# A change to a kernel

A Trainium2 kernel in Tile. Each change is traced through the code before it is run; then its result is given, and at the end why.

## The inputs

From the reference program:

~~~python
kernel_name = 'mk_seq_preln_d1_jaxref_r8_1a4176'
_drawn_inputs = setup_inputs
def setup_inputs(seed: int=0):
    np.random.seed(seed)
    _w = jnp.asarray
    def _L0_attn_setup():
        import jax, jax.numpy as jnp
        import numpy as np
        NUM_HEADS = 8
        MAXLEN = 256
        NEG = -4294967295.0
        def silu(x):
            return x * jax.nn.sigmoid(x)
        key = jax.random.key(seed)
        ks = jax.random.split(key, 6)
        B, S, D = (4, 256, 128)
        std = 0.02
        return {'x': jax.random.normal(ks[0], (B, S, D), jnp.float32), 'Wq': jax.random.normal(ks[1], (D, D), jnp.float32) * std, 'Wk': jax.random.normal(ks[2], (D, D), jnp.float32) * std, 'Wv': jax.random.normal(ks[3], (D, D), jnp.float32) * std, 'Wu': jax.random.normal(ks[4], (D, D), jnp.float32) * std, 'rel_bias': jax.random.normal(ks[5], (2 * MAXLEN - 1, NUM_HEADS), jnp.float32) * std}
    _L0_attn_in = _L0_attn_setup()
    def _L0_ffn_setup():
        import jax, jax.numpy as jnp
        import numpy as np
        D_MODEL = 128
        HIDDEN = 512
        NUM_EXPERTS = 8
        TOP_K = 2
        key = jax.random.key(seed)
        k_x, k_g, k_in, k_out = jax.random.split(key, 4)
        bound_in = 1.0 / HIDDEN
        bound_out = 1.0 / D_MODEL
        x = jax.random.normal(k_x, (2, 256, D_MODEL), dtype=jnp.float32)
        w_gate = jax.random.uniform(k_g, (NUM_EXPERTS, D_MODEL), dtype=jnp.float32, minval=-D_MODEL ** (-0.5), maxval=D_MODEL ** (-0.5))
        w_in = jax.random.uniform(k_in, (NUM_EXPERTS, HIDDEN, D_MODEL), dtype=jnp.float32, minval=-bound_in, maxval=bound_in)
        w_out = jax.random.uniform(k_out, (NUM_EXPERTS, D_MODEL, HIDDEN), dtype=jnp.float32, minval=-bound_out, maxval=bound_out)
        return {'x': x, 'w_gate': w_gate, 'w_in': w_in, 'w_out': w_out}
    _L0_ffn_in = _L0_ffn_setup()
    _d = {'L0_attn_x': _L0_attn_in['x'], 'L0_attn_Wq': _L0_attn_in['Wq'], 'L0_attn_Wk': _L0_attn_in['Wk'], 'L0_attn_Wv': _L0_attn_in['Wv'], 'L0_attn_Wu': _L0_attn_in['Wu'], 'L0_attn_rel_bias': _L0_attn_in['rel_bias'], 'L0_ffn_w_gate': _L0_ffn_in['w_gate'], 'L0_ffn_w_in': _L0_ffn_in['w_in'], 'L0_ffn_w_out': _L0_ffn_in['w_out']}
    _x0 = _d['L0_attn_x']
    _d['L0_attn_x'] = jax.random.normal(jax.random.fold_in(jax.random.key(seed), 1), (4, 1024, 128), dtype=_x0.dtype)
    del _x0
    return _d
def setup_inputs(seed=0):
    import zlib
    import numpy as np
    out = dict(_drawn_inputs(seed))
    spreads = {}
    factors = {'L0_attn_Wq': 8.0,
     'L0_attn_Wk': 8.0,
     'L0_attn_Wv': 8.0,
     'L0_attn_Wu': 8.0,
     'L0_attn_rel_bias': 8.0,
     'L0_ffn_w_gate': 200.0,
     'L0_ffn_w_in': 200.0,
     'L0_ffn_w_out': 200.0}
    for name, (base, spread) in spreads.items():
        noise = np.random.default_rng([zlib.crc32(name.encode()), seed]).standard_normal(out[name].shape)
        drawn = base * np.exp(spread * noise) if base else spread * noise
        out[name] = jnp.asarray(drawn.astype(out[name].dtype))
    for name, factor in factors.items():
        out[name] = (out[name] * factor).astype(out[name].dtype)
    return out
~~~

## The kernel

This version passes the check below.

~~~python
from contextlib import ExitStack
import concourse.bass as bass
import concourse.tile as tile
from concourse import mybir
from concourse.masks import make_identity
from concourse._compat import with_exitstack
F32 = mybir.dt.float32
BF16 = mybir.dt.bfloat16
AF = mybir.ActivationFunctionType
ALU = mybir.AluOpType
AX = mybir.AxisListType
PSUM = bass.MemoryType.PSUM
DRAM = bass.MemoryType.DRAM
P = 128
H = 8
HD = 16
NQ = 4
MAXLEN = 256
NEAR = 384
TAB = 512
SB = 512
TPB = SB // P
E = 8
HID = 512
EPS = 1e-5
NEG = -4294967295.0
SCALE = 1.0 / HD**0.5
OFF = -3.0e38
EULER = 2.718281828459045
@with_exitstack
def preln_silu_attention_moe(
    ctx: ExitStack,
    tc: tile.TileContext,
    x: bass.AP,
    wq: bass.AP,
    wk: bass.AP,
    wv: bass.AP,
    wu: bass.AP,
    rel_biasT: bass.AP,
    w_gateT: bass.AP,
    w_in: bass.AP,
    w_outT: bass.AP,
    out: bass.AP,
):
    nc = tc.nc
    B, S, D = x.shape
    NR = rel_biasT.shape[1]
    NT = S // P
    NB = S // SB
    NC = HID // P
    cpool = ctx.enter_context(tc.tile_pool(name="cpool", bufs=1))
    xpool = ctx.enter_context(tc.tile_pool(name="xpool", bufs=B))
    bpool = ctx.enter_context(tc.tile_pool(name="bpool", bufs=2))
    wpool = ctx.enter_context(tc.tile_pool(name="wpool", bufs=3))
    spool = ctx.enter_context(tc.tile_pool(name="spool", bufs=2))
    wload = ctx.enter_context(tc.tile_pool(name="wload", bufs=2))
    dpool = ctx.enter_context(tc.tile_pool(name="dram", bufs=1, space=DRAM))
    ps_s = ctx.enter_context(tc.tile_pool(name="ps_s", bufs=1, space=PSUM))
    ps_a = ctx.enter_context(tc.tile_pool(name="ps_a", bufs=1, space=PSUM))
    ps_m = ctx.enter_context(tc.tile_pool(name="ps_m", bufs=3, space=PSUM))
    def misc():
        return ps_m.tile([P, SB], F32, tag="misc", name="misc")
    xs = [xpool.tile([P, NT, D], F32, tag="x", name=f"x{b}") for b in range(B)]
    def load_x(b, blk):
        t0 = blk * TPB
        nc.sync.dma_start(
            xs[b][:, t0 : t0 + TPB, :],
            x[b, blk * SB : (blk + 1) * SB, :].rearrange("(i p) d -> p i d", p=P),
        )
    NPAD = MAXLEN - 1 + TAB
    rb = cpool.tile([H, NPAD], F32, tag="rb", name="rb")
    nc.sync.dma_start(rb[:, NPAD - NR :], rel_biasT)
    load_x(0, 0)
    wcat = cpool.tile([P, 4, D], F32, tag="wcat", name="wcat")
    for i, w in ((1, wk), (0, wq), (2, wv), (3, wu)):
        nc.scalar.dma_start(wcat[:, i, :], w)
    nc.vector.tensor_copy(
        rb[:, : NPAD - NR], rb[:, NPAD - NR : NPAD - NR + 1].to_broadcast([H, NPAD - NR])
    )
    ext = dpool.tile([H, NPAD], F32, tag="ext", name="ext")
    nc.sync.dma_start(ext[:, :], rb)
    load_x(0, 1)
    near = cpool.tile([P, 2, NQ, TAB], F32, tag="near", name="near")
    for par in range(2):
        nc.sync.dma_start(
            near[:, par, :, :],
            bass.AP(
                ext.tensor, ext.offset + par * NPAD, [[1, P], [2 * NPAD, NQ], [1, TAB]]
            ),
        )
    cfar = cpool.tile([P, H], F32, tag="cfar", name="cfar")
    nc.scalar.dma_start(
        cfar, bass.AP(rel_biasT.tensor, rel_biasT.offset, [[0, P], [NR, H]])
    )
    def near_of(k0, par, d0, n):
        a = near[:, par, k0, TAB - 1 - d0 : TAB - d0]
        return bass.AP(a.tensor, a.offset, [list(a.ap[0]), [TAB, 2], [-1, n]])
    wgT = cpool.tile([P, E], F32, tag="wgT", name="wgT")
    nc.scalar.dma_start(wgT, w_gateT)
    experts_in = []
    for e0 in range(0, E, 2):
        if e0 in (0, 4):
            load_x(1, e0 // 4)
        both = []
        for tag, w in (("w_in", w_in), ("w_out", w_outT)):
            t = wload.tile([P, 2, NC, D], F32, tag=tag, name=f"{tag}_{e0}")
            nc.sync.dma_start(t, w[e0 : e0 + 2].rearrange("e (c p) d -> p e c d", p=P))
            both.append(t)
        experts_in.append(both)
    for n in range(2 * NB, B * NB):
        load_x(n // NB, n % NB)
    ident = cpool.tile([P, P], F32, tag="ident", name="ident")
    make_identity(nc, ident)
    mhalf = cpool.tile([P, TPB], F32, tag="mhalf", name="mhalf")
    nc.gpsimd.memset(mhalf, -0.5)
    wk2 = cpool.tile([P, 2, D], F32, tag="wk2", name="wk2")
    nc.vector.memset(wk2, 0.0)
    for par in range(2):
        nc.vector.tensor_copy(
            wk2[:, par, :].rearrange("p (k q c) -> p k q c", k=NQ, q=2)[:, :, par, :],
            wcat[:, 1, :].rearrange("p (k q c) -> p k q c", k=NQ, q=2)[:, :, par, :],
        )
    vps = [cpool.tile([P, NT, 2, NQ, 2, HD], F32, tag=f"vp{i}", name=f"vp{i}") for i in range(2)]
    euler = cpool.tile([P, TPB], F32, tag="euler", name="euler")
    ones8 = cpool.tile([P, H], BF16, tag="ones8", name="ones8")
    rank = cpool.tile([P, TPB, E], F32, tag="rank", name="rank")
    def constants():
        nc.vector.memset(vps[0], 0.0)
        nc.vector.tensor_scalar(cfar, cfar, SCALE, None, ALU.mult)
        nc.gpsimd.memset(ones8, 1.0)
        nc.gpsimd.affine_select(
            out=ones8, in_=ones8, compare_op=ALU.is_ge, fill=0.0,
            base=0, pattern=[[-HD, H]], channel_multiplier=1,
        )
        nc.gpsimd.affine_select(
            out=ones8, in_=ones8, compare_op=ALU.is_ge, fill=0.0,
            base=HD - 1, pattern=[[HD, H]], channel_multiplier=-1,
        )
        for par in range(2):
            diag = near[:, par, :, TAB - P :]
            nc.gpsimd.affine_select(
                out=diag, in_=diag, compare_op=ALU.is_ge, fill=NEG,
                base=P - 1, pattern=[[0, NQ], [-1, P]], channel_multiplier=-1,
            )
        nc.gpsimd.memset(euler, EULER)
        nc.gpsimd.iota(
            rank, pattern=[[0, TPB], [-1, E]], base=E, channel_multiplier=0,
            allow_small_or_imprecise_dtypes=True,
        )
        nc.vector.memset(vps[1], 0.0)
    wfold = cpool.tile([P, E, D], F32, tag="wfold", name="wfold")
    LATER = True
    def fold():
        for e0, both in zip(range(0, E, 2), experts_in):
            for e in range(2):
                yield 0.9, not LATER
                pt = misc()
                for c in range(NC):
                    nc.tensor.matmul(
                        pt[:, :D], both[0][:, e, c, :], both[1][:, e, c, :],
                        start=(c == 0), stop=(c == NC - 1),
                    )
                nc.scalar.copy(wfold[:, e0 + e, :], pt[:, :D])
    def layernorm_T(src, dst, copy):
        yield 0.0, LATER
        st = spool.tile([P, TPB, 3], F32, tag="st", name="st")
        for i in range(0, TPB, 2):
            nc.vector.bn_stats(
                st[:, i : i + 2, :].rearrange("p i s -> p (i s)"),
                src[:, i : i + 2, :].rearrange("p i d -> p d i"),
            )
        rs = spool.tile([P, TPB], F32, tag="rs", name="rs")
        nc.vector.tensor_scalar(rs, st[:, :, 2], 1.0 / D, EPS, ALU.mult, ALU.add)
        nm = spool.tile([P, TPB], F32, tag="nm", name="nm")
        nc.vector.tensor_scalar(nm, st[:, :, 1], -1.0, None, ALU.mult)
        rstd = spool.tile([P, TPB], F32, tag="rstd", name="rstd")
        nc.gpsimd.tensor_tensor(rstd, rs, mhalf, ALU.pow)
        xn = spool.tile([P, TPB, D], F32, tag="xn", name="xn")
        for i in range(TPB):
            nc.gpsimd.tensor_scalar(
                xn[:, i, :], src[:, i, :], nm[:, i : i + 1], rstd[:, i : i + 1],
                ALU.add, ALU.mult,
            )
        yield 0.0, LATER
        yield 0.45, LATER
        pt = misc()
        for i in range(TPB):
            nc.tensor.transpose(pt[:, i * P : (i + 1) * P], xn[:, i, :], ident)
        copy(dst, pt)
    batches = {}
    def prepare(b, blk):
        if blk == 0:
            batches[b] = {
                "qT": bpool.tile([P, S], F32, tag="qT", name=f"qT{b}"),
                "kT": bpool.tile([P, 2, S], F32, tag="kT", name=f"kT{b}"),
                "vu": bpool.tile([P, NT, 2 * D], F32, tag="vu", name=f"vu{b}"),
                "x2": bpool.tile([P, NT, D], F32, tag="x2", name=f"x2{b}"),
                "vp": vps[b % 2],
            }
        qT, kT, vu, vp = (batches[b][n] for n in ("qT", "kT", "vu", "vp"))
        t0 = blk * TPB
        s0 = blk * SB
        xnT = spool.tile([P, SB], F32, tag="xnT", name="xnT")
        yield from layernorm_T(xs[b][:, t0 : t0 + TPB, :], xnT, nc.scalar.copy)
        for par in range(2):
            yield 0.86, par == 0
            pt = misc()
            nc.tensor.matmul(pt, wk2[:, par, :], xnT, start=True, stop=True)
            nc.scalar.activation(kT[:, par, s0 : s0 + SB], pt, AF.Silu)
        yield 0.86, not LATER
        pt = misc()
        nc.tensor.matmul(pt, wcat[:, 0, :], xnT, start=True, stop=True)
        nc.scalar.activation(qT[:, s0 : s0 + SB], pt, AF.Silu)
        nz = spool.tile([P, 2, SB], BF16, tag="nz", name="nz")
        nc.vector.tensor_scalar(nz, kT[:, :, s0 : s0 + SB], 0.0, None, ALU.not_equal)
        for i0 in range(0, TPB, 2):
            yield 0.9, i0 == 0
            pt = misc()
            for i in range(i0, i0 + 2):
                nc.tensor.matmul(
                    pt[:, (i - i0) * 2 * D : (i - i0 + 1) * 2 * D],
                    xnT[:, i * P : (i + 1) * P],
                    wcat[:, 2:, :].rearrange("p w d -> p (w d)"),
                    start=True, stop=True,
                )
            nc.scalar.activation(
                vu[:, t0 + i0 : t0 + i0 + 2, :].rearrange("p i d -> p (i d)"), pt, AF.Silu
            )
        yield 0.6, LATER
        pt = misc()
        for i in range(TPB):
            for par in range(2):
                nc.tensor.matmul(
                    pt[:, i * H : (i + 1) * H], nz[:, par, i * P : (i + 1) * P], ones8,
                    start=(par == 0), stop=(par == 1),
                )
        kmask = spool.tile([P, TPB, H], F32, tag="kmask", name="kmask")
        nc.vector.tensor_scalar(
            kmask.rearrange("p i h -> p (i h)"), pt[:, : TPB * H], 0.0, None, ALU.not_equal
        )
        for par in range(2):
            nc.gpsimd.tensor_tensor(
                vp[:, t0 : t0 + TPB, par, :, par, :],
                vu[:, t0 : t0 + TPB, :D].rearrange("p i (k q c) -> p i k q c", k=NQ, q=2)[
                    :, :, :, par, :
                ],
                kmask.rearrange("p i (k q) -> p i k q", q=2)[:, :, :, par]
                .unsqueeze(3)
                .to_broadcast([P, TPB, NQ, HD]),
                ALU.mult,
            )
    def attend(b, blk):
        qT, kT, vp = (batches[b][n] for n in ("qT", "kT", "vp"))
        q0 = blk * SB
        acc = ps_a.tile([P, SB], F32, tag="av", name="av")
        batches[b]["acc", blk] = acc
        jd = blk * TPB
        units = []
        for par in range(2):
            units += [[(par, j)] for j in range(jd + 1)]
            units.append([(par, jd + 1), (par, jd + 3)])
        units.append([(0, jd + 2), (1, jd + 2)])
        last = units[-1][-1]
        def scores(unit):
            ps = ps_s.tile([P, NQ, SB], F32, tag="sc", name="sc")
            w = wpool.tile([P, NQ, SB], F32, tag="w", name="w")
            parts = []
            c = 0
            for par, j in unit:
                lo = max(q0, j * P)
                n = q0 + SB - lo
                d0 = lo - j * P
                for k in range(NQ):
                    nc.tensor.matmul(
                        ps[:, k, c : c + n],
                        kT[k * 32 : (k + 1) * 32, par, j * P : (j + 1) * P],
                        qT[k * 32 : (k + 1) * 32, lo : lo + n],
                        start=True, stop=True,
                    )
                nn = n if d0 == 0 else max(0, min(n, NEAR - d0))
                parts.append((par, j, c, n, d0, nn))
                c += n
            for k0 in range(0, NQ, 2):
                c1 = 0
                for par, j, c, n, d0, nn in parts:
                    if nn:
                        nc.vector.tensor_tensor(
                            w[:, k0 : k0 + 2, c : c + nn],
                            ps[:, k0 : k0 + 2, c : c + nn],
                            near_of(k0, par, d0, nn),
                            ALU.add,
                        )
                        c1 = c + nn
                if c1:
                    nc.scalar.activation(
                        w[:, k0 : k0 + 2, :c1], w[:, k0 : k0 + 2, :c1], AF.Silu, scale=SCALE
                    )
                for par, j, c, n, d0, nn in parts:
                    if nn < n:
                        for k in range(k0, k0 + 2):
                            h = 2 * k + par
                            nc.scalar.activation(
                                w[:, k, c + nn : c + n], ps[:, k, c + nn : c + n], AF.Silu,
                                bias=cfar[:, h : h + 1], scale=SCALE,
                            )
            return parts, w
        def weigh(parts, w):
            for par, j, c, n, _, _ in parts:
                for k in range(NQ):
                    nc.tensor.matmul(
                        acc[k * 32 : (k + 1) * 32, SB - n :],
                        vp[:, j, par, k, :, :].rearrange("p q c -> p (q c)"),
                        w[:, k, c : c + n],
                        start=((par, j) == (0, 0)), stop=((par, j) == last),
                    )
        return units, scores, weigh
    def finish(b, blk, then):
        vu, x2, acc = (batches[b][n] for n in ("vu", "x2", ("acc", blk)))
        t0 = blk * TPB
        yield 0.0, not LATER
        av_sb = spool.tile([P, SB], F32, tag="av_sb", name="av_sb")
        nc.scalar.copy(av_sb, acc)
        yield 0.45, LATER
        pt = misc()
        for i in range(TPB):
            nc.tensor.transpose(pt[:, i * P : (i + 1) * P], av_sb[:, i * P : (i + 1) * P], ident)
        at = spool.tile([P, TPB, D], F32, tag="at", name="at")
        nc.vector.tensor_tensor(
            at, pt.rearrange("p (i d) -> p i d", d=D), vu[:, t0 : t0 + TPB, D:], ALU.mult
        )
        nc.gpsimd.tensor_tensor(
            x2[:, t0 : t0 + TPB, :], at, xs[b][:, t0 : t0 + TPB, :], ALU.add
        )
        after.add(then)
    def experts(b, blk):
        x2 = batches[b]["x2"]
        t0 = blk * TPB
        xT = spool.tile([P, SB], F32, tag="x2T", name="x2T")
        yield from layernorm_T(x2[:, t0 : t0 + TPB, :], xT, nc.vector.tensor_copy)
        yield 0.9, LATER
        pt = misc()
        for i in range(TPB):
            nc.tensor.matmul(
                pt[:, i * E : (i + 1) * E], xT[:, i * P : (i + 1) * P], wgT,
                start=True, stop=True,
            )
        lg = spool.tile([P, TPB, E], F32, tag="lg", name="lg")
        nc.vector.tensor_copy(lg.rearrange("p i e -> p (i e)"), pt[:, : TPB * E])
        def small(tag):
            return spool.tile([P, TPB], F32, tag=tag, name=tag)
        def eight(tag):
            return spool.tile([P, TPB, E], F32, tag=tag, name=tag)
        def wide(t):
            return t.unsqueeze(2).to_broadcast([P, TPB, E])
        def first_of_largest(v, k):
            m = small(f"m{k}")
            nc.vector.tensor_reduce(m, v, AX.X, ALU.max)
            oh = eight(f"oh{k}")
            nc.vector.tensor_tensor(oh, v, wide(m), ALU.is_equal)
            nc.vector.tensor_tensor(oh, oh, rank, ALU.mult)
            top = small(f"top{k}")
            nc.vector.tensor_reduce(top, oh, AX.X, ALU.max)
            nc.vector.tensor_tensor(oh, oh, wide(top), ALU.is_equal)
            return m, oh
        yield 0.0, LATER
        m1, oh1 = first_of_largest(lg, 1)
        yield 0.0, LATER
        rest = eight("rest")
        nc.vector.scalar_tensor_tensor(rest, oh1, OFF, lg, ALU.mult, ALU.add)
        m2, oh2 = first_of_largest(rest, 2)
        d = small("d")
        nc.vector.tensor_tensor(d, m2, m1, ALU.subtract)
        ex = small("ex")
        nc.gpsimd.tensor_tensor(ex, euler, d, ALU.pow)
        yield 0.0, LATER
        yield 0.0, LATER
        den = small("den")
        nc.vector.tensor_scalar(den, ex, 1.0, None, ALU.add)
        g1 = small("g1")
        nc.vector.reciprocal(g1, den)
        g2 = small("g2")
        nc.vector.tensor_tensor(g2, ex, g1, ALU.mult)
        nc.vector.tensor_tensor(oh1, oh1, wide(g1), ALU.mult)
        nc.vector.tensor_tensor(oh2, oh2, wide(g2), ALU.mult)
        gates = eight("gates")
        nc.vector.tensor_tensor(gates, oh1, oh2, ALU.add)
        EH = SB // D
        y = spool.tile([P, TPB, D], F32, tag="y", name="y")
        for i in range(TPB):
            gy = spool.tile([P, E, D], F32, tag="gy", name="gy")
            for e0 in range(0, E, EH):
                yield 0.86, not LATER
                pt = misc()
                nc.tensor.matmul(
                    pt, xT[:, i * P : (i + 1) * P],
                    wfold[:, e0 : e0 + EH, :].rearrange("p e d -> p (e d)"),
                    start=True, stop=True,
                )
                nc.vector.tensor_tensor(
                    gy[:, e0 : e0 + EH, :],
                    pt.rearrange("p (e d) -> p e d", d=D),
                    gates[:, i, e0 : e0 + EH].unsqueeze(2).to_broadcast([P, EH, D]),
                    ALU.mult,
                )
            nc.gpsimd.tensor_tensor(gy[:, :4, :], gy[:, :4, :], gy[:, 4:, :], ALU.add)
            nc.gpsimd.tensor_tensor(gy[:, :2, :], gy[:, :2, :], gy[:, 2:4, :], ALU.add)
            nc.gpsimd.tensor_tensor(gy[:, 0, :], gy[:, 0, :], gy[:, 1, :], ALU.add)
            nc.gpsimd.tensor_tensor(y[:, i, :], gy[:, 0, :], x2[:, t0 + i, :], ALU.add)
        nc.sync.dma_start(
            out[b, blk * SB : (blk + 1) * SB, :].rearrange("(i p) d -> p i d", p=P), y
        )
    class Lane:
        def __init__(self):
            self.parts = []
            self.ahead = None
        def add(self, part):
            self.parts.append(part)
        def peek(self):
            while self.ahead is None and self.parts:
                self.ahead = next(self.parts[0], None)
                if self.ahead is None:
                    self.parts.pop(0)
            return self.ahead
        def run(self):
            self.ahead = next(self.parts[0], None)
            if self.ahead is None:
                self.parts.pop(0)
    lanes = closing, before, after = Lane(), Lane(), Lane()
    SLOT = 1.75
    left = 0.0
    def slot():
        nonlocal left
        left = min(left, 0.5) + SLOT
        stopped = set()
        ran = set()
        while len(stopped) < len(lanes):
            for lane in lanes:
                if lane in stopped:
                    continue
                ahead = lane.peek()
                if ahead is None or (ahead[1] and lane in ran) or ahead[0] > left:
                    stopped.add(lane)
                    continue
                left -= ahead[0]
                lane.run()
                ran.add(lane)
    with tc.manual_schedule():
        before.add(prepare(0, 0))
        while before.peek():
            before.run()
            if batches and "ready" not in batches:
                batches["ready"] = True
                constants()
        pending = None
        for b in range(B):
            for blk in range(NB):
                if (b, blk) == (0, 0):
                    before.add(prepare(0, 1))
                    after.add(fold())
                    before.add(prepare(1, 0))
                    before.add(prepare(1, 1))
                elif blk == 0 and b + 1 < B:
                    before.add(prepare(b + 1, 0))
                    before.add(prepare(b + 1, 1))
                units, scores, weigh = attend(b, blk)
                for unit in units:
                    now = scores(unit)
                    if pending:
                        pending[0](*pending[1:])
                        if pending[0] is not weigh:
                            pb, pblk = pending_of
                            closing.add(finish(pb, pblk, experts(pb, pblk)))
                    pending = (weigh, *now)
                    slot()
                pending_of = b, blk
                if (b, blk) == (0, 0):
                    while before.peek() and len(before.parts) > 2:
                        before.run()
                elif blk == NB - 1:
                    while before.peek():
                        before.run()
        pending[0](*pending[1:])
        for lane in lanes:
            while lane.peek():
                lane.run()
        closing.add(finish(B - 1, NB - 1, experts(B - 1, NB - 1)))
        for lane in lanes:
            while lane.peek():
                lane.run()
_INS = [
    "L0_attn_x", "L0_attn_Wq", "L0_attn_Wk", "L0_attn_Wv", "L0_attn_Wu", "L0_attn_rel_bias",
    "L0_ffn_w_gate", "L0_ffn_w_in", "L0_ffn_w_out",
]
def kernel(**inputs):
    import numpy as np
    import concourse.bacc as bacc
    from concourse.bass_utils import run_bass_kernel_spmd
    nc = bacc.Bacc("TRN2", target_bir_lowering=False, num_devices=1)
    arrays, args = {}, []
    for name in _INS:
        a = np.asarray(inputs[name])
        if name == "L0_ffn_w_gate":
            a = a.T
        elif name == "L0_attn_rel_bias":
            a = a[::-1].T
        elif name == "L0_ffn_w_out":
            a = a.transpose(0, 2, 1)
        a = np.ascontiguousarray(a)
        arrays[f"in_{name}"] = a
        args.append(
            nc.dram_tensor(f"in_{name}", a.shape, mybir.dt.from_np(a.dtype), kind="ExternalInput").ap()
        )
    shape = inputs["L0_attn_x"].shape
    args.append(nc.dram_tensor("out_0", shape, F32, kind="ExternalOutput").ap())
    with tile.TileContext(nc) as tc:
        preln_silu_attention_moe(tc, *args)
    r = run_bass_kernel_spmd(nc, [arrays], core_ids=[0])
    return r.results[0]["out_0"]
~~~

## The check

Each version is built for the chip and then run in the instruction-level simulator with its race detector on. The run must end, and the outputs must be finite and agree with the reference within bounds. A version can fail by a data race, a semaphore race, a deadlock, NaN or inf, wrong values, a read of memory that it has not written, or a refusal by the build. The simulator fills memory that was never written with NaN and refuses most reads of bytes that still belong to an earlier tile. Tile gives a tile its slot at its first write; tiles of one tag take their slots in the order in which the code first writes them, while other ready work may be reordered; a deadlock over slots is found when the kernel is built.

## Change 1, to the kernel above

~~~diff
--- before.py
+++ after.py
@@ -153,7 +153,7 @@
     def fold():
         for e0, both in zip(range(0, E, 2), experts_in):
             for e in range(2):
-                yield 0.9, not LATER
+                yield 0.9, 0.0, 0.27, not LATER
                 pt = misc()
                 for c in range(NC):
                     nc.tensor.matmul(
@@ -162,7 +162,7 @@
                     )
                 nc.scalar.copy(wfold[:, e0 + e, :], pt[:, :D])
     def layernorm_T(src, dst, copy):
-        yield 0.0, LATER
+        yield 0.0, 1.1, 0.0, LATER
         st = spool.tile([P, TPB, 3], F32, tag="st", name="st")
         for i in range(0, TPB, 2):
             nc.vector.bn_stats(
@@ -181,8 +181,9 @@
                 xn[:, i, :], src[:, i, :], nm[:, i : i + 1], rstd[:, i : i + 1],
                 ALU.add, ALU.mult,
             )
-        yield 0.0, LATER
-        yield 0.45, LATER
+        yield 0.0, 0.0, 0.0, LATER
+        on_act = copy == nc.scalar.copy
+        yield 0.45, 0.0 if on_act else 0.69, 0.58 if on_act else 0.0, LATER
         pt = misc()
         for i in range(TPB):
             nc.tensor.transpose(pt[:, i * P : (i + 1) * P], xn[:, i, :], ident)
@@ -203,18 +204,18 @@
         xnT = spool.tile([P, SB], F32, tag="xnT", name="xnT")
         yield from layernorm_T(xs[b][:, t0 : t0 + TPB, :], xnT, nc.scalar.copy)
         for par in range(2):
-            yield 0.86, par == 0
+            yield 0.86, 0.0, 0.6, par == 0
             pt = misc()
             nc.tensor.matmul(pt, wk2[:, par, :], xnT, start=True, stop=True)
             nc.scalar.activation(kT[:, par, s0 : s0 + SB], pt, AF.Silu)
-        yield 0.86, not LATER
+        yield 0.86, 0.7, 0.6, not LATER
         pt = misc()
         nc.tensor.matmul(pt, wcat[:, 0, :], xnT, start=True, stop=True)
         nc.scalar.activation(qT[:, s0 : s0 + SB], pt, AF.Silu)
         nz = spool.tile([P, 2, SB], BF16, tag="nz", name="nz")
         nc.vector.tensor_scalar(nz, kT[:, :, s0 : s0 + SB], 0.0, None, ALU.not_equal)
         for i0 in range(0, TPB, 2):
-            yield 0.9, i0 == 0
+            yield 0.9, 0.0, 0.6, i0 == 0
             pt = misc()
             for i in range(i0, i0 + 2):
                 nc.tensor.matmul(
@@ -226,7 +227,7 @@
             nc.scalar.activation(
                 vu[:, t0 + i0 : t0 + i0 + 2, :].rearrange("p i d -> p (i d)"), pt, AF.Silu
             )
-        yield 0.6, LATER
+        yield 0.6, 0.19, 0.0, LATER
         pt = misc()
         for i in range(TPB):
             for par in range(2):
@@ -254,12 +255,27 @@
         q0 = blk * SB
         acc = ps_a.tile([P, SB], F32, tag="av", name="av")
         batches[b]["acc", blk] = acc
+        def extent(j):
+            lo = max(q0, j * P)
+            n = q0 + SB - lo
+            d0 = lo - j * P
+            return lo, n, d0, n if d0 == 0 else max(0, min(n, NEAR - d0))
+        def near_columns(unit):
+            return sum(extent(j)[3] for _, j in unit)
         jd = blk * TPB
+        by_parity = [
+            [[(par, j)] for j in range(jd + 1)] + [[(par, jd + 1), (par, jd + 3)]]
+            for par in range(2)
+        ]
+        units = by_parity[0] + by_parity[1] + [[(0, jd + 2), (1, jd + 2)]]
+        far = [u for u in units if near_columns(u) < SB // 2]
+        rest = [u for u in units if near_columns(u) >= SB // 2]
         units = []
-        for par in range(2):
-            units += [[(par, j)] for j in range(jd + 1)]
-            units.append([(par, jd + 1), (par, jd + 3)])
-        units.append([(0, jd + 2), (1, jd + 2)])
+        while far or rest:
+            if far:
+                units.append(far.pop(0))
+            if rest:
+                units.append(rest.pop(0))
         last = units[-1][-1]
         def scores(unit):
             ps = ps_s.tile([P, NQ, SB], F32, tag="sc", name="sc")
@@ -267,9 +283,7 @@
             parts = []
             c = 0
             for par, j in unit:
-                lo = max(q0, j * P)
-                n = q0 + SB - lo
-                d0 = lo - j * P
+                lo, n, d0, nn = extent(j)
                 for k in range(NQ):
                     nc.tensor.matmul(
                         ps[:, k, c : c + n],
@@ -277,7 +291,6 @@
                         qT[k * 32 : (k + 1) * 32, lo : lo + n],
                         start=True, stop=True,
                     )
-                nn = n if d0 == 0 else max(0, min(n, NEAR - d0))
                 parts.append((par, j, c, n, d0, nn))
                 c += n
             for k0 in range(0, NQ, 2):
@@ -313,14 +326,24 @@
                         w[:, k, c : c + n],
                         start=((par, j) == (0, 0)), stop=((par, j) == last),
                     )
-        return units, scores, weigh
+        def load(unit):
+            dve = act = 0.0
+            for _, j in unit:
+                _, n, _, nn = extent(j)
+                if nn:
+                    dve += 2 * (0.16 + 0.00208 * nn)
+                    act += 2 * (0.1 + 0.0019 * nn)
+                if nn < n:
+                    act += 4 * (0.12 + 0.00095 * (n - nn))
+            return dve, act
+        return units, scores, weigh, load
     def finish(b, blk, then):
         vu, x2, acc = (batches[b][n] for n in ("vu", "x2", ("acc", blk)))
         t0 = blk * TPB
-        yield 0.0, not LATER
+        yield 0.0, 0.0, 0.0, not LATER
         av_sb = spool.tile([P, SB], F32, tag="av_sb", name="av_sb")
         nc.scalar.copy(av_sb, acc)
-        yield 0.45, LATER
+        yield 0.45, 0.69, 0.0, LATER
         pt = misc()
         for i in range(TPB):
             nc.tensor.transpose(pt[:, i * P : (i + 1) * P], av_sb[:, i * P : (i + 1) * P], ident)
@@ -337,7 +360,7 @@
         t0 = blk * TPB
         xT = spool.tile([P, SB], F32, tag="x2T", name="x2T")
         yield from layernorm_T(x2[:, t0 : t0 + TPB, :], xT, nc.vector.tensor_copy)
-        yield 0.9, LATER
+        yield 1.0, 0.19, 0.0, LATER
         pt = misc()
         for i in range(TPB):
             nc.tensor.matmul(
@@ -362,9 +385,9 @@
             nc.vector.tensor_reduce(top, oh, AX.X, ALU.max)
             nc.vector.tensor_tensor(oh, oh, wide(top), ALU.is_equal)
             return m, oh
-        yield 0.0, LATER
+        yield 0.0, 1.0, 0.0, LATER
         m1, oh1 = first_of_largest(lg, 1)
-        yield 0.0, LATER
+        yield 0.0, 1.6, 0.0, LATER
         rest = eight("rest")
         nc.vector.scalar_tensor_tensor(rest, oh1, OFF, lg, ALU.mult, ALU.add)
         m2, oh2 = first_of_largest(rest, 2)
@@ -372,8 +395,8 @@
         nc.vector.tensor_tensor(d, m2, m1, ALU.subtract)
         ex = small("ex")
         nc.gpsimd.tensor_tensor(ex, euler, d, ALU.pow)
-        yield 0.0, LATER
-        yield 0.0, LATER
+        yield 0.0, 0.0, 0.0, LATER
+        yield 0.0, 1.0, 0.0, LATER
         den = small("den")
         nc.vector.tensor_scalar(den, ex, 1.0, None, ALU.add)
         g1 = small("g1")
@@ -389,7 +412,7 @@
         for i in range(TPB):
             gy = spool.tile([P, E, D], F32, tag="gy", name="gy")
             for e0 in range(0, E, EH):
-                yield 0.86, not LATER
+                yield 0.86, 0.69, 0.0, not LATER
                 pt = misc()
                 nc.tensor.matmul(
                     pt, xT[:, i * P : (i + 1) * P],
@@ -426,24 +449,35 @@
             if self.ahead is None:
                 self.parts.pop(0)
     lanes = closing, before, after = Lane(), Lane(), Lane()
-    SLOT = 1.75
-    left = 0.0
-    def slot():
-        nonlocal left
-        left = min(left, 0.5) + SLOT
+    SIDE = 1.8
+    SLOT = 3.7
+    left = [0.0, 0.0, 0.0]
+    def open_slot(dve, act):
+        for i, (had, more) in enumerate(zip(left, (SIDE, SLOT - dve, SLOT - act))):
+            left[i] = min(had, 0.9) + more
+        ran.clear()
+    ran = set()
+    def side(most=100.0):
         stopped = set()
-        ran = set()
-        while len(stopped) < len(lanes):
+        while len(stopped) < len(lanes) and most > 0.0:
             for lane in lanes:
                 if lane in stopped:
                     continue
                 ahead = lane.peek()
-                if ahead is None or (ahead[1] and lane in ran) or ahead[0] > left:
+                if (
+                    ahead is None
+                    or (ahead[-1] and lane in ran)
+                    or any(t > max(l, 0.0) for t, l in zip(ahead, left))
+                ):
                     stopped.add(lane)
                     continue
-                left -= ahead[0]
+                for i in range(3):
+                    left[i] -= ahead[i]
+                most -= ahead[0]
                 lane.run()
                 ran.add(lane)
+                if most <= 0.0:
+                    break
     with tc.manual_schedule():
         before.add(prepare(0, 0))
         while before.peek():
@@ -462,17 +496,20 @@
                 elif blk == 0 and b + 1 < B:
                     before.add(prepare(b + 1, 0))
                     before.add(prepare(b + 1, 1))
-                units, scores, weigh = attend(b, blk)
+                units, scores, weigh, load = attend(b, blk)
                 for unit in units:
                     now = scores(unit)
+                    open_slot(*load(unit))
+                    side(0.8)
                     if pending:
                         pending[0](*pending[1:])
                         if pending[0] is not weigh:
                             pb, pblk = pending_of
                             closing.add(finish(pb, pblk, experts(pb, pblk)))
                     pending = (weigh, *now)
-                    slot()
+                    side()
                 pending_of = b, blk
+                print('LAG',b,blk,[len(l.parts) for l in lanes],[round(x,2) for x in left])
                 if (b, blk) == (0, 0):
                     while before.peek() and len(before.parts) > 2:
                         before.run()
~~~

### Trace

**Step 1. Hunks in order.**
- `fold`, `layernorm_T`, `prepare`: each `yield` becomes four values (side, DVE, ACT, later flag). `on_act` is new. No buffer changes.
- `attend`: `extent(j)` and `near_columns` are new. `units` is split into `far` and `rest` and interleaved. This touches the order of the `sc` and `w` tiles, the `acc` bank (tag `av`, bufs=1), and the meaning of `start` and `last`.
- `scores`: `lo, n, d0, nn` come from `extent`.
- `load` is new and is returned as a fourth value.
- `finish`, `experts`: yields widened.
- Scheduler: `left` is a list, `ran` is shared and cleared in `open_slot`, and `side(most)` replaces `slot()`.
- Main loop: `open_slot` and `side(0.8)` now sit between `scores` and the pending `weigh`. A `print` is added.

**Step 2. Does every producer match the new tuple?** `side` reads `ahead[-1]` and `zip(ahead, left)`, which is three costs. The yields are: `fold` 1, `layernorm_T` 3, `prepare` 4 sites, `finish` 2, `experts` 6 sites. Every one printed in the kernel appears in the diff with four values. `left` is changed only by item assignment, so no `nonlocal` is needed. `ran` is bound before `open_slot` is first called. `copy == nc.scalar.copy` can only alter a cost, whichever way it compares.

**Step 3. Is `(0, 0)` still the first unit?** The flag is `start=((par, j) == (0, 0))`. If another unit came first, its sums would be erased when the start matmul came.
- Block 0: q0=0, jd=0. j=0 gives nn=512. Pair (1,3) gives 384+128=512. Unit (0,2),(1,2) gives 256+256=512. `far` is empty and the order is the old one, first (0,0), last (1,2).
- Block 1: q0=512, jd=4. nn is 0 for j=0 (d0=512), 0 for j=1 (d0=384), 128 for j=2, 256 for j=3, 512 for j=4. The test is `< 256`, so `far` is (0,0),(0,1),(0,2),(1,0),(1,1),(1,2), and `rest` has seven units. The merge is (0,0),(0,3),(0,1),(0,4),(0,2),(0,5)+(0,7),(1,0),(1,3),(1,1),(1,4),(1,2),(1,5)+(1,7),(0,6)+(1,6).

S=1024 gives NB=2, so there is no block 2. (0,0) leads both times, with n=512, so each of its four matmuls covers all 512 columns of its quadrant. The PSUM page says a first matmul clears the bank by quadrants written. Each k has its own quadrant, so no k clears another's bits.

**Step 4. Is `last` right?** `units[-1][-1]` is (1,2) and (1,6). `rest` outlasts `far` by one, so the diagonal unit ends the list. All 16 (par, j) pairs of block 1 appear once: 6 + 4 + 4 + 2. Nothing is added after the stop.

**Step 5. Does `extent` keep the score columns?** The formulas are the removed ones. Two-part units occur only with d0=0 and nn=n, so `c1` covers contiguous columns written by both adds. Single parts have c=0: j=3 writes 0:256 from the add and 256:512 from the biased activation. `w` is fully written. The `near` start index for d0=256 is 511-256=255 and it runs down 128, inside TAB. For d0=128 it starts at 383 and runs down 256 to 128. Both fit.

**Step 6. Can the single `av` slot deadlock?** The new `acc` is first written by `weigh` of the new block's first unit, which is issued in slot 2. The old one must be copied by `finish` before that. In slot 1: `scores`, `open_slot`, `side(0.8)`, old `weigh`, `closing.add(finish…)`, `side()`. The first stage costs `0.0, 0.0, 0.0, not LATER`. The cost test `0 > max(l, 0.0)` is never true, and the flag is False. `stopped` is fresh and `closing` is the first lane. So the copy is issued in slot 1, provided no older finish still blocks that lane.

**Step 7. Could an older finish block it?** Its second stage costs 0.45 side and 0.69 DVE, and is LATER. In slot 2 `ran` is cleared. Side is at least 1.8. DVE is SLOT minus the load: the pair (1,3) in block 0 loads 0.64+2.13=2.77 and leaves 0.93. Unit (0,3) in block 1 loads 1.38 and leaves 2.32. Both exceed 0.69, and `closing` is served first in `side(0.8)`. Stage two therefore runs in slot 2 of every block. The lane is empty long before the next finish.

**Step 8. Can `left` starve a stage for ever?** The heaviest DVE stage is 1.6. The carry is up to 0.9, so even a 0.93 slot can reach 1.83, and the far slots of block 1 with nn=0 give 3.7. ACT loads peak near 2.63, leaving 1.07 against a need of at most 0.6. No budget is negative.

**Step 9. The `vu` rotation, bufs=2.** `prepare(2, 0)` starts in block (1,0) and its `vu` write lies behind three LATER layernorm stages and the LATER kT stage, so slot 4 is the earliest. `finish(0, 1)` reads the old `vu` in slot 2. The read is issued first.

**Step 10. The `x2` rotation.** x2 of batch 2 is first written by `finish(2, 0)` in slot 2 of block (2,1), so `experts(0, 1)` must be fully issued by then. It is queued in slot 2 of (1,0), behind `fold` and `experts(0, 0)`. One `experts` needs DVE 1.1+0.69+0.19+1.0+1.6+1.0+8·0.69 = 11.1 and side 8.3. Block 0 offers about 5.3 DVE over 5 slots, block 1 about 30 over 13. From (1,0) to (2,0) that is about 41 DVE and 23 slots of side 1.8, against two experts, four prepares at 2.0 and finishes, about 32 at worst. `fold` (7.2 side) fits in the 18 slots of batch 0. Batch 3 meets the same sum with less backlog. The margin holds, though it is budget rather than a guard that keeps it.

**Step 11. `vps` reuse and work before the pending `weigh`.** `prepare(2, ·)` overwrites `vps[0]`, which the last `weigh` of (0,1) reads, and that `weigh` now follows `side(0.8)` in slot 1. The `vp` write is `prepare`'s last stage, and its LATER gates (`ahead[-1] and lane in ran`) need many slots. `ran` is not cleared between the two sides. kT readers are only `scores` and the `nz` read in `prepare`, and qT readers only `scores`, all issued by then.

**Step 12. Shared `xn`, `misc` and `w`.** `xn` is live in at most one prepare and one experts, for two slots. `misc` is written and read inside one stage. `w` has two live tiles of three. PSUM is still 4+1+3 banks.

**Step 13. Is the data ready?** The forced loops after (0,0) and after each block `NB - 1` remain, so each prepare precedes its attend. The final drains are unchanged. `print` uses only existing names.

**Step 14. Weighing.** No wrong-value path, stale read or new operand was found. The riskiest new access is the interleaved accumulation into `acc`, closed by `units.append(far.pop(0))` putting (0,0) first. Next is slot reuse for `av`, closed by the zero-cost, non-later first stage of `finish`. The residual risk is a build-time slot deadlock on `x2` should the backlog exceed the estimate. The forecast is a pass.

Verdict before the run: it passes the check (chance of passing: 90 in 100).

### Result

The version deadlocked.

~~~text
DeadlockException: Deadlock detected!
Tile x23_1463 (needed by I-2237, InstTensorTensor from kernel.py::354) is waiting for a slot of tag 'x2' of pool 'bpool' (bufs=2); all of that tag's slots are held by x21_404, x22_863.
If the tiles on a line above must be live at the same time, raise bufs= for their tag or give some of them another tag.
  line 552, in kernel: with tile.TileContext(nc) as tc:
~~~

## Trying a fix

`x23`, the `x2` tile of batch 3, gets its first write in `finish(3, 0)`, about slot 2 of block (3,1). The two slots of the tag are held by `x21` and `x22`, so reads in `experts(1, 1)` are not yet all issued. Step 10 summed DVE and side costs apart. One `experts` has eight LATER stages, one per slot, then eight `0.86` stages under `SIDE = 1.8`: at best 11 slots, so 22 per batch against 5 + 13 = 18. `fold`, the prepares served first and the slots with 0.93 DVE left likely ate the rest. The widened yields with `SIDE` set it off. A repair must free the write from the `after` lane's lag. `xpool` has `bufs=B`, one slot per batch, without forced draining; `qT`, `kT` and `vu` do not wait for `experts`.

~~~diff
--- before.py
+++ after.py
@@ -196,5 +196,5 @@
                 "kT": bpool.tile([P, 2, S], F32, tag="kT", name=f"kT{b}"),
                 "vu": bpool.tile([P, NT, 2 * D], F32, tag="vu", name=f"vu{b}"),
-                "x2": bpool.tile([P, NT, D], F32, tag="x2", name=f"x2{b}"),
+                "x2": xpool.tile([P, NT, D], F32, tag="x2", name=f"x2{b}"),
                 "vp": vps[b % 2],
             }
~~~

With B = 4 slots and four batches, no `x2` tile waits for an earlier one, whatever the backlog, and the final drains finish every `experts`. The tag grows from 8 to 16 KiB per partition; the pools then total about 194 KiB of roughly 208. A later slot deadlock hidden by this one would have to lie in the last blocks or the drains, where `av` is still freed by the zero-cost stage. That risk is small. Chance of passing: 90 in 100.

The patched version passed the check.

The run confirms that `x2` was the only tag over which the build deadlocked; the patched version was not run on a chip. How far the `after` lane lags is not shown here. One sentence of the try names the wrong trigger: `SIDE = 1.8` is above the old `SLOT = 1.75`, and its carry is capped at 0.9 where the old cap was 0.5. The best case of 11 slots per `experts`, and so the 22 against 18, holds for the first kernel too. What change 1 makes tighter is the DVE and ACT cost that each stage must now also find. The patch cures the fault and keeps the new pacing whole. It gives up 8 KiB per partition and leaves the backlog in place. Draining `after` before `finish(b, 0)` would be another place to mend; it was not tried.

## Why change 1 failed

Under `tc.manual_schedule()` each engine keeps the order in which the code issues its instructions, so a read issued after a write on the same engine cannot free the slot which that write needs. No guard ties `finish` to the `after` lane. In the first kernel only pacing kept it ahead: a stage paid one cost against `SLOT = 1.75`. Change 1 adds DVE and ACT budgets, and a carry above 0.9 is lost.

On a chip. The build stops while the instructions are being ordered, so no program exists and nothing reaches a chip.

The trace in hindsight. Step 10 went wrong. It reached the right tag and mechanism, then closed with "Batch 3 meets the same sum with less backlog" and "The margin holds". Its totals are about right, but it treated the whole offer as spendable.

Four `experts` at 11 slots each need 44 slots. From slot 2 of (0,1), the earliest start, to the slot before the failing write there are 54. The two lanes served first and the short DVE slots have to fit in the other ten. In far slots with 3.7 DVE, the LATER gate and `min(had, 0.9)` discard much of the rest. Backlog therefore grows towards batch 3.

Step 8 argued that no stage starves for ever, which says nothing of a deadline. Step 9 gives slot 4 as the earliest `vu` write; the `i0 == 0` gate makes it slot 5, and its conclusion stands. Step 14 named the deadlock on `x2` as the residual risk but did not recount it.

To carry over. When a change re-paces side work that holds rotating tiles in a manually ordered kernel, count slots per work item, including one-per-slot gates, capped carry and the work served first, up to the last batch's first write of each tag. Where that count leaves no clear room, give the tag a slot for every tile that may still be held, or issue the old tile's last reads before the new tile's first write. Comparing summed budgets is not enough.
